# Splitting the constant loads into three semaphores, moving the later ones behind the statistics loads, and moving the output-weight split after the first batch's weight scaling

A Trainium2 kernel in raw Bass, reviewed for correctness before it was run.

## The reference

~~~python
import numpy as np
import jax
import jax.numpy as jnp
def _softmax(x, axis=-1):
    return jax.nn.softmax(x, axis=axis)
def _gelu(x):
    return jax.nn.gelu(x, approximate=True)
def _silu(x):
    return jax.nn.silu(x)
def _sigmoid(x):
    return jax.nn.sigmoid(x)
def _layernorm(x, axis=-1, eps=1e-5):
    m = jnp.mean(x, axis=axis, keepdims=True)
    v = jnp.var(x, axis=axis, keepdims=True)
    return (x - m) / jnp.sqrt(v + eps)
def _scatter_add(tgt, idx, src, axis=0):
    return tgt.at[idx].add(src)
def _segment_sum(src, seg, n):
    return jax.ops.segment_sum(src, seg, n)
kernel_name = 'mk_conv_preact_d1_conv_nhwc256_5d8b51'
def setup_inputs(seed: int = 0):
    np.random.seed(seed)
    _w = jnp.asarray
    def _rec_inputs():
        import jax
        import jax.numpy as jnp
        _gk = jax.random.key(seed)
        x = -0.0003929 + 0.9999 * jax.random.normal(jax.random.fold_in(_gk, 1), (2, 128, 256, 256), jnp.float32)
        return x
    x = _rec_inputs()
    def _L0_conv_setup():
        import jax, jax.numpy as jnp
        import numpy as np
        NUM_HEADS = 4
        key = jax.random.key(seed)
        ks = jax.random.split(key, 5)
        B, T, F, C = (2, 128, 256, 256)
        s = 1.0 / np.sqrt(C)
        return {'x': jax.random.normal(ks[0], (B, T, F, C), jnp.float32), 'w_in': jax.random.normal(ks[1], (3 * C, C), jnp.float32) * s, 'b_in': jax.random.normal(ks[2], (3 * C,), jnp.float32) * 0.01, 'w_out': jax.random.normal(ks[3], (C, C), jnp.float32) * s, 'b_out': jax.random.normal(ks[4], (C,), jnp.float32) * 0.01, 'band': 16}
    _L0_conv_all = _L0_conv_setup()
    _L0_conv_in = {k: v for k, v in _L0_conv_all.items() if k in ('w_in', 'b_in', 'w_out', 'b_out', )}
    del _L0_conv_all
    return {
        "x": x,
        "L0_conv_w_in": _L0_conv_in["w_in"],
        "L0_conv_b_in": _L0_conv_in["b_in"],
        "L0_conv_w_out": _L0_conv_in["w_out"],
        "L0_conv_b_out": _L0_conv_in["b_out"],
    }
def reference(x, L0_conv_w_in, L0_conv_b_in, L0_conv_w_out, L0_conv_b_out):
    import jax
    import jax.numpy as jnp
    def _L0_conv_ref(x, w_in, b_in, w_out, b_out, band):
        import jax, jax.numpy as jnp
        import numpy as np
        NUM_HEADS = 4
        B, T, F, C = x.shape
        H = NUM_HEADS
        D = C // H
        x2 = x.reshape(B * T, F, C)
        qkv = x2 @ w_in.T + b_in
        q, k, v = jnp.split(qkv, 3, axis=-1)
        def heads(t):
            return t.reshape(B * T, F, H, D).transpose(0, 2, 1, 3)
        q, k, v = (heads(q), heads(k), heads(v))
        scores = jnp.einsum('bhid,bhjd->bhij', q, k) / jnp.sqrt(jnp.asarray(D, x.dtype))
        i = jnp.arange(F)[:, None]
        j = jnp.arange(F)[None, :]
        keep = jnp.abs(i - j) <= band
        scores = jnp.where(keep, scores, -jnp.inf)
        attn = jax.nn.softmax(scores, axis=-1)
        out = jnp.einsum('bhij,bhjd->bhid', attn, v)
        out = out.transpose(0, 2, 1, 3).reshape(B * T, F, C)
        y = out @ w_out.T + b_out
        return y.reshape(B, T, F, C)
    def _gn(v, G=32, eps=1e-5):
        B_, H_, W_, C_ = v.shape
        g = v.reshape(B_, H_, W_, G, C_ // G)
        m = jnp.mean(g, axis=(1, 2, 4), keepdims=True)
        s = jnp.var(g, axis=(1, 2, 4), keepdims=True)
        return ((g - m) / jnp.sqrt(s + eps)).reshape(v.shape)
    def _ln_c(v, eps=1e-6):
        m = jnp.mean(v, axis=-1, keepdims=True)
        s = jnp.var(v, axis=-1, keepdims=True)
        return (v - m) / jnp.sqrt(s + eps)
    def _ln_t(v, eps=1e-5):
        m = jnp.mean(v, axis=-1, keepdims=True)
        s = jnp.var(v, axis=-1, keepdims=True)
        return (v - m) / jnp.sqrt(s + eps)
    def _to_tokens(v):
        B_, H_, W_, C_ = v.shape
        return v.reshape(B_, H_ * W_, C_)
    def _from_tokens(t, like):
        return t.reshape(like.shape)
    x = x + _L0_conv_ref(_gn(x), L0_conv_w_in, L0_conv_b_in, L0_conv_w_out, L0_conv_b_out, 16)
    return x
_drawn_inputs = setup_inputs
def setup_inputs(seed=0):
    import zlib
    import numpy as np
    out = dict(_drawn_inputs(seed))
    spreads = {}
    factors = {'L0_conv_b_in': 4.876, 'L0_conv_b_out': 6.043}
    for name, (base, spread) in spreads.items():
        noise = np.random.default_rng([zlib.crc32(name.encode()), seed]).standard_normal(out[name].shape)
        drawn = base * np.exp(spread * noise) if base else spread * noise
        out[name] = jnp.asarray(drawn.astype(out[name].dtype))
    for name, factor in factors.items():
        out[name] = (out[name] * factor).astype(out[name].dtype)
    return out
~~~

## The kernel before

This version passed the check below.

~~~python
from contextlib import ExitStack
import numpy as np
import concourse.bass as bass
from concourse import mybir
from concourse.alu_op_type import AluOpType as ALU
F32 = mybir.dt.float32
F32R = mybir.dt.float32r
ACT = mybir.ActivationFunctionType
AX_X = mybir.AxisListType.X
P = 128
HEADS = 4
BAND = 16
GROUPS = 32
EPS = 1e-5
MASKED = -1e30
QB = 32
KB = 64
XRING = 4
STAT_RING = 4
CHUNK = 4
def block_order(seq):
    wide = seq // KB
    even = [(KB * a + BAND, KB * a, 2 * a + 1) for a in range(wide)]
    odd = [((KB * a - BAND) % seq, (KB * a - QB) % seq, 2 * a) for a in range(wide)]
    return even + odd
def constants(seq):
    mask = np.full((P, seq // QB, KB), MASKED, np.float32)
    for blk, (q0, k0, _) in enumerate(block_order(seq)):
        q = (q0 + np.arange(QB)) % seq
        k = (k0 + np.arange(KB)) % seq
        keep = np.abs(q[:, None] - k[None, :]) <= BAND
        mask[:, blk][np.tile(keep, (HEADS, 1))] = 0.0
    unit = np.eye(P, dtype=np.float32)
    size = 2 * P // GROUPS
    average = np.kron(np.eye(P // size, dtype=np.float32), np.full((size, size), 1.0 / size, np.float32))
    spread = np.kron(np.eye(GROUPS, dtype=np.float32), np.ones((1, size), np.float32))
    return mask.reshape(P, -1), unit, average, spread
class Row:
    def __init__(self, fixed, turn=None):
        self.fixed, self.turn = fixed, turn
    def __add__(self, n):
        return Row(self.fixed + n, self.turn)
    def __sub__(self, n):
        return self + -n
    def over(self, n):
        if self.turn is None:
            return self.fixed // n
        return self.turn * (XRING // n) + self.fixed // n
    def slot(self, n):
        return self.fixed % n
    def counts(self, per_row=1):
        return (self.over(1) + 1) * per_row
def banded_attention(nc, x, w_in_t, w_out_t, b_in_c, b_out_r, mask_d, unit_d, average_d, spread_d, out):
    B, R, SEQ, C = x.shape
    D = C // HEADS
    KH = C // P
    TT = SEQ // P
    NB = SEQ // QB
    W3 = 3 * C
    ROWS = B * R
    QSCALE = float(D) ** -0.5
    assert (B, HEADS * QB, KH, TT, D, KB) == (2, P, 2, 2, 64, 2 * QB) and 2 * BAND == QB
    HALO = BAND
    BLOCKS = block_order(SEQ)
    GS = C // GROUPS
    LEAD = CHUNK
    EARLY = 2
    LOOP0, LOOP0_END = EARLY, R - 10
    LOOP1, LOOP1_END = R, ROWS - XRING
    GATHER = R - LEAD - EARLY
    EIGHTHS = {GATHER - 3: (0,), GATHER - 2: (1,), GATHER - 1: (2,), GATHER: (3, 4), GATHER + 1: (5, 6, 7)}
    MEET, SPREAD, SCALE = GATHER + 2, GATHER + 3, GATHER + 4
    assert (LOOP0_END - LOOP0) % XRING == 0 and (LOOP1_END - LOOP1) % XRING == 0
    assert LOOP0_END <= GATHER - 3 and CHUNK == XRING == 4 and R % (CHUNK * STAT_RING) == 0
    x_rows = x.rearrange("b r (t p) c -> p (b r) t c", p=P)
    x_chunks = x.rearrange("b r s c -> (b r s) c").rearrange("(n p j) c -> p n j c", p=P, j=CHUNK * TT)
    out_rows = out.rearrange("b r (t p) c -> p (b r) t c", p=P)
    with ExitStack() as ctx:
        def sb(name, shape, dt=F32):
            return ctx.enter_context(nc.sbuf_tensor(name, shape, dt))
        def psum(name, shape):
            return ctx.enter_context(nc.psum_tensor(name, shape, F32))
        def sem(name):
            return ctx.enter_context(nc.semaphore(name))
        unit = sb("unit", [P, P])
        average = sb("average", [P, P])
        spread = sb("spread", [GROUPS, C])
        lanes_mean = sb("lanes_mean", [P, P])
        mask = sb("mask", [P, NB * KB])
        b_in = sb("b_in", [P, W3 // P])
        bq = sb("bq", [P, KH])
        b_out = sb("b_out", [P, C])
        w_in = sb("w_in", [P, KH, W3])
        w_out = sb("w_out", [P, KH, C])
        w_scaled = sb("w_scaled", [P, KH, W3])
        w_hi = [sb(f"w_hi{b}", [P, KH, W3], F32R) for b in range(B)]
        w_lo = [sb(f"w_lo{b}", [P, KH, W3], F32R) for b in range(B)]
        wo_hi = sb("wo_hi", [P, KH, C], F32R)
        wo_lo = sb("wo_lo", [P, KH, C], F32R)
        stat_x = sb("stat_x", [P, STAT_RING, CHUNK * TT, C])
        moments = sb("moments", [P, KH, R // 2, 6])
        nat_x = sb("nat_x", [P, KH, CHUNK * TT, P])
        nat_moments = sb("nat_moments", [P, GROUPS, R // CHUNK, 6])
        nat_stat = sb("nat_stat", [P, GROUPS, 2])
        nat_off = sb("nat_off", [P, GROUPS])
        nat_cols = sb("nat_cols", [GROUPS, 2])
        stat = sb("stat", [P, KH, 2])
        neg_mean = [sb(f"neg_mean{b}", [P, KH]) for b in range(B)]
        rstd = sb("rstd", [P, KH])
        t1 = sb("t1", [P, KH])
        t2 = sb("t2", [P, KH])
        scrap = sb("scrap", [P, 1])
        xr = sb("xr", [P, XRING, TT, C])
        res = sb("res", [P, XRING, TT, C])
        xT = sb("xT", [P, 2, 2, KH, HALO + SEQ], F32R)
        q_sb = sb("q_sb", [P, KH, NB, 2, QB])
        k_sb = sb("k_sb", [P, KH, SEQ])
        v_even = sb("v_even", [P, 2, TT, C])
        v_odd = sb("v_odd", [P, 2, TT, C])
        score = sb("score", [P, NB, KB])
        peak = sb("peak", [P, NB])
        prob = sb("prob", [P, NB * KB])
        probT = sb("probT", [P, 4, HEADS, 2, QB])
        total = sb("total", [P, NB])
        oT = sb("oT", [P, 2, KH, SEQ + HALO], F32R)
        ps_x = psum("ps_x", [P, KH, SEQ])
        ps_qk = psum("ps_qk", [P, 4, SEQ])
        ps_v = psum("ps_v", [P, TT, C])
        ps_s = psum("ps_s", [P, NB, KB])
        ps_p = psum("ps_p", [P, 4, P])
        ps_o = psum("ps_o", [P, KH, SEQ])
        ps_y = psum("ps_y", [P, TT, C])
        stat_banks = [ps_x[:].rearrange("p a b -> p (a b)"), ps_v[:].rearrange("p a b -> p (a b)"),
                      ps_qk[:, 0:2].rearrange("p a b -> p (a b)"), ps_qk[:, 2:4].rearrange("p a b -> p (a b)")]
        ps_small = ps_p[:].rearrange("p a b -> p (a b)")
        consts_in = sem("consts_in")
        stat_in = [sem(f"stat_in{i}") for i in range(STAT_RING)]
        stat_turned = sem("stat_turned")
        stat_taken = sem("stat_taken")
        nat_in = [sem(f"nat_in{i}") for i in range(KH)]
        nat_taken = sem("nat_taken")
        fin_dve = sem("fin_dve")
        fin_pe = sem("fin_pe")
        fin_act = sem("fin_act")
        table_back = sem("table_back")
        w_made = sem("w_made")
        zeros_set = sem("zeros_set")
        bq_made = sem("bq_made")
        pe_idle = sem("pe_idle")
        pool_idle = sem("pool_idle")
        x_in = [sem(f"x_in{i}") for i in range(2)]
        x_turned = sem("x_turned")
        xhi_made = sem("xhi_made")
        xlo_made = sem("xlo_made")
        res_made = sem("res_made")
        qk_done = sem("qk_done")
        qk_kept = sem("qk_kept")
        x_wrapped = sem("x_wrapped")
        v_done = sem("v_done")
        v_kept = sem("v_kept")
        v_moved = [sem(f"v_moved{i}") for i in range(2)]
        s_done = sem("s_done")
        s_masked = sem("s_masked")
        peak_found = sem("peak_found")
        s_shifted = sem("s_shifted")
        exp_done = sem("exp_done")
        total_made = sem("total_made")
        total_inverted = sem("total_inverted")
        p_made = sem("p_made")
        p_turned = sem("p_turned")
        p_kept = sem("p_kept")
        o_done = sem("o_done")
        ohi_made = sem("ohi_made")
        olo_made = sem("olo_made")
        halo_made = sem("halo_made")
        y_done = sem("y_done")
        y_kept = sem("y_kept")
        y_out = [sem(f"y_out{i}") for i in range(XRING)]
        CONSTS = 8
        MEANS, VARIANCES, DEVIATIONS = (3, 21), (7, 22), (11, 26)
        W_PARTS = [slice(C, 2 * C), slice(0, C), slice(2 * C, W3)]
        QK_STEPS = 3 * KH
        block = ctx.enter_context(nc.Block())
        def main(eng, step):
            def quarters(t):
                if t.turn is None and t.fixed < EARLY:
                    return [t + t.fixed + LEAD, t + t.fixed + LEAD + 1]
                if t.turn is not None or t.fixed < GATHER:
                    return [t + EARLY + LEAD]
                return []
            for t in range(LOOP0):
                step(Row(t), 0, quarters(Row(t)))
            with eng.Fori(0, (LOOP0_END - LOOP0) // XRING) as turn:
                for k in range(XRING):
                    t = Row(LOOP0 + k, turn)
                    step(t, 0, quarters(t))
            for t in range(LOOP0_END, R):
                step(Row(t), 0, quarters(Row(t)))
            with eng.Fori(0, (LOOP1_END - LOOP1) // XRING) as turn:
                for k in range(XRING):
                    step(Row(LOOP1 + k, turn), 1, [])
            for t in range(LOOP1_END, ROWS):
                step(Row(t), 1, [])
        def at_step(t, n):
            return t.turn is None and t.fixed == n
        def stand_alone(eng, idle, row):
            if row.turn is not None:
                eng.sem_inc(idle, 1)
        def exists(row):
            return row.turn is not None or 0 <= row.fixed < ROWS
        def batch_of(row, b):
            return row.fixed // R if row.turn is None else b
        def later(row):
            return row.turn is not None or row.fixed >= 0
        @block.sync
        def _(sp):
            for dst, src in ((unit, unit_d), (average, average_d), (mask, mask_d), (b_in, b_in_c),
                             (b_out, b_out_r), (spread, spread_d)):
                sp.dma_start(dst[:], src).then_inc(consts_in, 16)
            sp.dma_start(w_in[:], w_in_t.rearrange("(k p) n -> p k n", p=P)).then_inc(consts_in, 16)
            sp.dma_start(w_out[:], w_out_t.rearrange("(k p) n -> p k n", p=P)).then_inc(consts_in, 16)
            def load_stat(place, turn_no, wait):
                if wait is not None:
                    sp.wait_ge(stat_turned, wait)
                sp.dma_start(stat_x[:, place:place + 1], x_chunks[:, bass.ds(turn_no, 1)]).then_inc(stat_in[place], 16)
            for n in range(STAT_RING):
                load_stat(n, n, None)
            with sp.Fori(0, R // CHUNK // STAT_RING - 1) as turn:
                for n in range(STAT_RING):
                    load_stat(n, turn * STAT_RING + STAT_RING + n, turn * (4 * STAT_RING) + 4 * (n + 1))
            def load_x(row):
                if row.turn is not None or row.fixed >= XRING:
                    sp.wait_ge(x_turned, (row - XRING + 1).counts())
                    sp.wait_ge(res_made, (row - XRING + 1).counts())
                at = row.slot(XRING)
                sp.dma_start(xr[:, at:at + 2], x_rows[:, bass.ds(row.over(1), 2)]).then_inc(
                    x_in[row.slot(XRING) // 2], 16)
            def load_nat(chunk, k):
                sp.dma_start(nat_x[:, k:k + 1], x_chunks[:, bass.ds(chunk + R // CHUNK, 1), :, P * k:P * (k + 1)]
                             ).then_inc(nat_in[k], 16)
            def next_nat(quarter):
                if quarter.slot(2) == 1 and (quarter.turn is not None or quarter.fixed + CHUNK < R):
                    sp.wait_ge(nat_taken, quarter.counts())
                    load_nat(quarter.over(CHUNK) + 1, quarter.slot(CHUNK) // 2)
            load_x(Row(0))
            load_x(Row(2))
            for k in range(KH):
                load_nat(0, k)
            for n in range(LEAD):
                next_nat(Row(n))
            def step(t, b, quarters):
                if t.fixed % 2 == 0 and exists(t + XRING):
                    load_x(t + XRING)
                if exists(t - 1):
                    store(t - 1)
                if exists(t + 1):
                    move_v(t + 1)
                for quarter in quarters:
                    next_nat(quarter)
            def store(row):
                sp.wait_ge(y_kept, row.counts())
                at = row.slot(XRING)
                sp.dma_start(out_rows[:, bass.ds(row.over(1), 1)], res[:, at:at + 1]).then_inc(y_out[at], 16)
            def move_v(row):
                sp.wait_ge(v_kept, row.counts())
                if later(row - 2):
                    sp.wait_ge(o_done, (row - 2).counts())
                h = row.slot(2)
                sp.dma_start(v_odd[QB:P, h], v_even[0:P - QB, h]).then_inc(v_moved[h], 16)
                sp.dma_start(v_odd[0:QB, h, 0], v_even[P - QB:P, h, TT - 1]).then_inc(v_moved[h], 16)
                sp.dma_start(v_odd[0:QB, h, 1], v_even[P - QB:P, h, 0]).then_inc(v_moved[h], 16)
            move_v(Row(0))
            main(sp, step)
            store(Row(ROWS - 1))
            for at in range(XRING):
                sp.wait_ge(y_out[at], 16 * (ROWS // XRING))
        @block.tensor
        def _(pe):
            def mm(o, l, r, start=True, stop=True):
                return pe.matmul(o, l, r, start=start, stop=stop)
            pe.wait_ge(consts_in, 16 * CONSTS)
            def turn_chunk(n, before):
                for bank in range(4):
                    k, u = bank // 2, bank % 2
                    if before is not None:
                        pe.wait_ge(stat_taken, before - 4 + bank + 1)
                    for j in range(4):
                        last = pe.transpose(stat_banks[bank][:, P * j:P * (j + 1)],
                                            stat_x[:, n, 4 * u + j, P * k:P * (k + 1)], unit[:])
                    last.then_inc(stat_turned, 1)
            for n in range(STAT_RING):
                pe.wait_ge(stat_in[n], 16)
                turn_chunk(n, 4 * n if n else None)
            with pe.Fori(0, R // CHUNK // STAT_RING - 1) as turn:
                for n in range(STAT_RING):
                    pe.wait_ge(stat_in[n], turn * 16 + 32)
                    turn_chunk(n, turn * (4 * STAT_RING) + 4 * (STAT_RING + n))
            def average_groups():
                pe.wait_ge(fin_dve, 2)
                mm(ps_small[:, 0:2 * KH], average[:], stat[:].rearrange("p a b -> p (a b)")).then_inc(fin_pe, 1)
                pe.wait_ge(fin_dve, 5)
                mm(ps_small[:, 8:8 + KH], average[:], t2[:]).then_inc(fin_pe, 1)
            def average_lanes(t):
                if at_step(t, MEET):
                    pe.wait_ge(fin_dve, 15)
                    mm(ps_small[:, 0:GROUPS], lanes_mean[:], nat_stat[:, :, 0])
                    mm(ps_small[0:GROUPS, 64:65], nat_stat[:, :, 0], lanes_mean[:, 0:1]).then_inc(fin_pe, 1)
                if at_step(t, SPREAD):
                    pe.wait_ge(fin_dve, 19)
                    mm(ps_small[0:GROUPS, 0:1], nat_off[:], lanes_mean[:, 0:1]).then_inc(fin_pe, 1)
            def spread_groups(t):
                if at_step(t, SPREAD):
                    pe.wait_ge(fin_dve, 20)
                    for k in range(KH):
                        last = mm(ps_small[:, 8 + 2 * k:10 + 2 * k], spread[:, P * k:P * (k + 1)], nat_cols[:])
                    last.then_inc(fin_pe, 1)
            def turn_x(row):
                pe.wait_ge(x_in[row.slot(XRING) // 2], (row.over(XRING) + 1) * 16)
                if later(row - 1):
                    pe.wait_ge(xlo_made, (row - 1).counts(KH))
                elif at_step(row, 0):
                    pe.wait_ge(stat_taken, 4 * (R // CHUNK) - 3)
                for k in range(KH):
                    for t in range(TT):
                        last = pe.transpose(ps_x[:, k, P * t:P * (t + 1)],
                                            xr[:, row.slot(XRING), t, P * k:P * (k + 1)], unit[:])
                last.then_inc(x_turned, 1)
            def three(o, l_hi, l_lo, r_hi, r_lo, k):
                mm(o, l_hi, r_hi, start=k == 0, stop=False)
                mm(o, l_hi, r_lo, start=False, stop=False)
                return mm(o, l_lo, r_hi, start=False, stop=k == KH - 1)
            def weights_split(row, b, n):
                if row.turn is None and row.fixed % R == 0:
                    pe.wait_ge(fin_dve, DEVIATIONS[b] + n)
            def project_k(row, b):
                weights_split(row, b, 1)
                pe.wait_ge(xlo_made, row.counts(KH))
                if later(row - 1):
                    pe.wait_ge(qk_kept, (row - 1).over(1) * QK_STEPS + KH)
                turned_product(row, b, (KH, KH + 1), slice(HALO, HALO + SEQ))
            def project_q(row, b):
                weights_split(row, b, 2)
                pe.wait_ge(x_wrapped, row.counts())
                if later(row - 1):
                    pe.wait_ge(qk_kept, (row - 1).counts(QK_STEPS))
                turned_product(row, b, range(KH), slice(0, SEQ))
            def turned_product(row, b, parts, tokens):
                h = row.slot(2)
                for m in parts:
                    cols = slice(P * m, P * (m + 1))
                    for k in range(KH):
                        last = three(ps_qk[:, m], w_hi[b][:, k, cols], w_lo[b][:, k, cols],
                                     xT[:, h, 0, k, tokens], xT[:, h, 1, k, tokens], k)
                    last.then_inc(qk_done, 1)
            def project_v(row, b):
                h = row.slot(2)
                weights_split(row, b, 3)
                if later(row - 1):
                    pe.wait_ge(v_kept, (row - 1).counts())
                for t in range(TT):
                    cols = slice(HALO + P * t, HALO + P * (t + 1))
                    for k in range(KH):
                        last = three(ps_v[:, t], xT[:, h, 0, k, cols], xT[:, h, 1, k, cols],
                                     w_hi[b][:, k, 2 * C:], w_lo[b][:, k, 2 * C:], k)
                last.then_inc(v_done, 1)
            def window(ap, start, size):
                if start + size <= SEQ:
                    return ap[:, start:start + size]
                n = SEQ - start
                assert n * 2 == size
                return ap.rearrange("p (a b) -> p a b", b=n)[:, ::-(SEQ // n - 1)]
            def scores(row):
                pe.wait_ge(qk_kept, row.counts(QK_STEPS))
                if later(row - 1):
                    pe.wait_ge(s_masked, (row - 1).counts())
                stand_alone(pe, pe_idle, row)
                for blk, (_, k0, place) in enumerate(BLOCKS):
                    for two in range(KH):
                        last = mm(ps_s[2 * QB * two:2 * QB * (two + 1), blk],
                                  q_sb[:, two, place].rearrange("p a b -> p (a b)"),
                                  window(k_sb[:, two], k0, KB))
                last.then_inc(s_done, 1)
            def turn_p(row):
                pe.wait_ge(p_made, row.counts())
                if later(row - 1):
                    pe.wait_ge(p_kept, (row - 1).counts(2))
                if at_step(row, MEET):
                    pe.wait_ge(fin_dve, 17)
                if at_step(row, SPREAD):
                    pe.wait_ge(fin_dve, VARIANCES[1])
                for i in range(4):
                    last = pe.transpose(ps_p[:, i], prob[:, P * i:P * (i + 1)], unit[:])
                last.then_inc(p_turned, 1)
            def weigh_v(row):
                half = row.slot(2)
                pe.wait_ge(p_kept, row.counts(2))
                pe.wait_ge(v_moved[half], (row.over(2) + 1) * 48)
                if later(row - 1):
                    pe.wait_ge(olo_made, (row - 1).counts(KH))
                stand_alone(pe, pe_idle, row)
                for i in range(4):
                    v, odd = (v_even, 1) if i < 2 else (v_odd, 0)
                    pair = slice(2 * (i % 2), 2 * (i % 2) + 2)
                    for h in range(HEADS):
                        o = ps_o[D * (h % 2):D * (h % 2 + 1), h // 2].rearrange("p (a u q) -> p a u q", u=2, q=QB)
                        last = mm(o[:, pair, odd], v[:, half, i % 2, D * h:D * (h + 1)], probT[:, i, h])
                last.then_inc(o_done, 1)
            def project_out(row):
                pe.wait_ge(halo_made, row.counts())
                if later(row - 1):
                    pe.wait_ge(y_kept, (row - 1).counts())
                for t in range(TT):
                    cols = slice(HALO + P * t, HALO + P * (t + 1))
                    for k in range(KH):
                        last = three(ps_y[:, t], oT[:, 0, k, cols], oT[:, 1, k, cols],
                                     wo_hi[:, k], wo_lo[:, k], k)
                last.then_inc(y_done, 1)
            turn_x(Row(0))
            average_groups()
            turn_x(Row(1))
            project_k(Row(0), 0)
            project_q(Row(0), 0)
            project_v(Row(0), 0)
            def step(t, b, quarters):
                scores(t)
                if later(t - 1):
                    weigh_v(t - 1)
                average_lanes(t)
                if exists(t + 1):
                    project_k(t + 1, batch_of(t + 1, b))
                    project_q(t + 1, batch_of(t + 1, b))
                if exists(t + 2):
                    turn_x(t + 2)
                spread_groups(t)
                if later(t - 1):
                    project_out(t - 1)
                turn_p(t)
                if exists(t + 1):
                    project_v(t + 1, batch_of(t + 1, b))
            main(pe, step)
            weigh_v(Row(ROWS - 1))
            project_out(Row(ROWS - 1))
        @block.scalar
        def _(act):
            def deviations(b):
                act.wait_ge(fin_dve, VARIANCES[b])
                act.activation(rstd[:], t1[:], ACT.Sqrt).then_inc(fin_act, 1)
            def bring_table():
                act.activation(scrap[:], b_in[:, 0:1], ACT.Exp).then_inc(table_back, 1)
            def split_w(b, n):
                act.wait_ge(w_made, 3 * b + n + 1)
                act.activation(w_hi[b][:, :, W_PARTS[n]], w_scaled[:, :, W_PARTS[n]], ACT.Identity).then_inc(fin_act, 1)
            def x_high(row, b):
                if row.turn is None and row.fixed % R == 0:
                    act.wait_ge(fin_dve, MEANS[b])
                act.wait_ge(x_turned, row.counts())
                if later(row - 2):
                    act.wait_ge(v_done, (row - 2).counts())
                for k in range(KH):
                    act.activation(xT[:, row.slot(2), 0, k, HALO:], ps_x[:, k], ACT.Identity,
                                   bias=neg_mean[b][:, k:k + 1]).then_inc(xhi_made, 1)
            def keep_k(row):
                act.wait_ge(qk_done, row.over(1) * 4 + KH)
                if later(row - 1):
                    act.wait_ge(s_done, (row - 1).counts())
                for m in range(KH):
                    act.activation(k_sb[:, m], ps_qk[:, KH + m], ACT.Identity,
                                   bias=b_in[:, KH + m:KH + m + 1]).then_inc(qk_kept, 1)
            def keep_q(row, m):
                act.wait_ge(qk_done, row.counts(4))
                for h in range(2):
                    lanes = slice(D * h, D * (h + 1))
                    act.activation(q_sb[lanes, m, :, h], ps_qk[lanes, m].rearrange("p (a b) -> p a b", b=QB),
                                   ACT.Identity, bias=bq[lanes, m:m + 1], scale=QSCALE).then_inc(qk_kept, 1)
            def keep_v(row):
                half = row.slot(2)
                act.wait_ge(v_done, row.counts())
                if later(row - 2):
                    act.wait_ge(o_done, (row - 2).counts())
                    act.wait_ge(v_moved[half], (row.over(2)) * 48)
                act.activation(v_even[:, half], ps_v[:], ACT.Identity).then_inc(v_kept, 1)
            def exponent(row):
                act.wait_ge(s_shifted, row.counts())
                if later(row - 1):
                    act.wait_ge(p_turned, (row - 1).counts())
                act.activation(prob[:], score[:].rearrange("p a b -> p (a b)"), ACT.Exp).then_inc(exp_done, 1)
            def keep_p(row):
                act.wait_ge(p_turned, row.counts())
                if later(row - 1):
                    act.wait_ge(o_done, (row - 1).counts())
                for c in range(2):
                    lanes = slice(KB * c, KB * (c + 1))
                    act.activation(probT[lanes, :, :, c], ps_p[lanes].rearrange("p i (h q) -> p i h q", q=QB),
                                   ACT.Identity).then_inc(p_kept, 1)
            def o_high(row):
                act.wait_ge(o_done, row.counts())
                if later(row - 1):
                    act.wait_ge(y_done, (row - 1).counts())
                for k in range(KH):
                    act.activation(oT[:, 0, k, 0:SEQ], ps_o[:, k], ACT.Identity,
                                   bias=b_in[:, 2 * KH + k:2 * KH + k + 1]).then_inc(ohi_made, 1)
            act.wait_ge(consts_in, 16 * CONSTS)
            act.wait_ge(zeros_set, 3)
            act.activation(bq[:], b_in[:, 0:KH], ACT.Identity, scale=QSCALE).then_inc(bq_made, 1)
            act.wait_ge(bq_made, 1)
            for k in range(KH):
                act.activation(wo_hi[:, k], w_out[:, k], ACT.Identity).then_inc(fin_act, 1)
            x_high(Row(0), 0)
            deviations(0)
            split_w(0, 0)
            split_w(0, 1)
            x_high(Row(1), 0)
            split_w(0, 2)
            bring_table()
            keep_k(Row(0))
            for m in range(KH):
                keep_q(Row(0), m)
            keep_v(Row(0))
            def step(t, b, quarters):
                if later(t - 1):
                    o_high(t - 1)
                exponent(t)
                if exists(t + 1):
                    keep_k(t + 1)
                    keep_q(t + 1, 0)
                if exists(t + 2):
                    x_high(t + 2, batch_of(t + 2, b))
                if exists(t + 1):
                    keep_q(t + 1, 1)
                keep_p(t)
                if exists(t + 1):
                    keep_v(t + 1)
                if at_step(t, SPREAD):
                    deviations(1)
                    bring_table()
                if at_step(t, SCALE):
                    for n in range(3):
                        split_w(1, n)
            main(act, step)
            o_high(Row(ROWS - 1))
        @block.gpsimd
        def _(pool):
            pool.memset(lanes_mean[:], 1.0 / P).then_inc(zeros_set, 1)
            pool.memset(q_sb[:], 0.0).then_inc(zeros_set, 1)
            pool.memset(probT[:], 0.0).then_inc(zeros_set, 1)
            pool.wait_ge(consts_in, 16 * CONSTS)
            def residual(row):
                pool.wait_ge(x_in[row.slot(XRING) // 2], (row.over(XRING) + 1) * 16)
                at = row.slot(XRING)
                if later(row - XRING):
                    pool.wait_ge(y_out[at], row.over(XRING) * 16)
                pool.tensor_tensor(res[:, at], xr[:, at], b_out[:].unsqueeze(1).broadcast_to([P, TT, C]),
                                   ALU.add).then_inc(res_made, 1)
            def halo(row):
                pool.wait_ge(olo_made, row.counts(KH))
                stand_alone(pool, pool_idle, row)
                pool.tensor_copy(oT[:, :, :, SEQ:SEQ + HALO], oT[:, :, :, 0:HALO]).then_inc(halo_made, 1)
            def wrap_x(row):
                pool.wait_ge(xlo_made, row.counts(KH))
                stand_alone(pool, pool_idle, row)
                h = row.slot(2)
                pool.tensor_copy(xT[:, h, :, :, 0:HALO], xT[:, h, :, :, SEQ:SEQ + HALO]).then_inc(x_wrapped, 1)
            residual(Row(0))
            wrap_x(Row(0))
            residual(Row(1))
            def step(t, b, quarters):
                if exists(t + 1):
                    wrap_x(t + 1)
                if later(t - 1):
                    halo(t - 1)
                if exists(t + 2):
                    residual(t + 2)
            main(pool, step)
            halo(Row(ROWS - 1))
        @block.vector
        def _(dve):
            def take_stats(bank, k, pair_no):
                return dve.bn_stats(moments[:, k, bass.ds(pair_no, 1)].rearrange("p a s -> p (a s)"), bank)
            def take_quarter(quarter):
                n = quarter.slot(CHUNK)
                dve.wait_ge(nat_in[n // 2], (quarter.over(CHUNK) + 1) * 16)
                for j in range(GROUPS // 4):
                    at = (GROUPS // 4 * (n % 2) + j) * GS
                    last = dve.bn_stats(nat_moments[:, GROUPS // 4 * n + j, bass.ds(quarter.over(CHUNK), 1)]
                                        .rearrange("p a s -> p (a s)"), nat_x[:, n // 2, :, at:at + GS])
                last.then_inc(nat_taken, 1)
            def then(count, ins):
                ins.then_inc(fin_dve, 1)
                dve.wait_ge(fin_dve, count)
            def gather(t):
                if t.turn is None:
                    for u in EIGHTHS.get(t.fixed, ()):
                        if u % 2 == 0:
                            dve.wait_ge(nat_taken, R - 3 + u // 2)
                        for g in range(GROUPS // 8 * u, GROUPS // 8 * (u + 1)):
                            last = dve.bn_aggr(nat_stat[:, g], nat_moments[:, g].rearrange("p a s -> p (a s)"))
                        if u == 7:
                            last.then_inc(fin_dve, 1)
            def meet(t):
                if at_step(t, MEET):
                    dve.wait_ge(fin_pe, 3)
                    then(16, dve.tensor_copy(nat_cols[:, 0:1], ps_small[0:GROUPS, 64:65]))
                    then(17, dve.tensor_tensor(nat_off[:], nat_stat[:, :, 0], ps_small[:, 0:GROUPS], ALU.subtract))
                    then(18, dve.tensor_tensor(nat_off[:], nat_off[:], nat_off[:], ALU.mult))
                    then(19, dve.tensor_tensor(nat_off[:], nat_off[:], nat_stat[:, :, 1], ALU.add))
                if at_step(t, SPREAD):
                    dve.wait_ge(fin_pe, 4)
                    then(20, dve.tensor_copy(nat_cols[:, 1:2], ps_small[0:GROUPS, 0:1]))
            def take_channels(t):
                if at_step(t, SPREAD):
                    dve.wait_ge(fin_pe, 5)
                    both = ps_small[:, 8:8 + 2 * KH].rearrange("p (k a) -> p k a", a=2)
                    then(21, dve.tensor_scalar(neg_mean[1][:], both[:, :, 0], -1.0, None, ALU.mult))
                    then(22, dve.tensor_scalar(t1[:], both[:, :, 1], EPS, None, ALU.add))
            def finish_turned():
                dve.wait_ge(stat_taken, 4 * (R // CHUNK))
                for k in range(KH):
                    then(1 + k, dve.bn_aggr(stat[:, k], moments[:, k].rearrange("p a s -> p (a s)")))
                dve.wait_ge(fin_pe, 1)
                g = ps_small[:, 0:2 * KH].rearrange("p (a b) -> p a b", b=2)
                then(3, dve.tensor_scalar(neg_mean[0][:], g[:, :, 0], -1.0, None, ALU.mult))
                then(4, dve.tensor_tensor(t1[:], stat[:, :, 0], neg_mean[0][:], ALU.add))
                then(5, dve.tensor_tensor(t2[:], t1[:], t1[:], ALU.mult))
                dve.wait_ge(fin_pe, 2)
                then(6, dve.tensor_scalar(t1[:], g[:, :, 1], EPS, None, ALU.add))
                then(7, dve.tensor_tensor(t1[:], ps_small[:, 8:8 + KH], t1[:], ALU.add))
            def invert(b):
                n = VARIANCES[b]
                dve.wait_ge(fin_act, KH + 4 * b + 1)
                then(n + 1, dve.reciprocal(rstd[:], rstd[:]))
                then(n + 2, dve.scalar_tensor_tensor(out=t2[:], in0=rstd[:], scalar=-0.5, in1=rstd[:],
                                                     op0=ALU.mult, op1=ALU.mult))
                then(n + 3, dve.tensor_tensor(t2[:], t2[:], t1[:], ALU.mult))
                then(n + 4, dve.scalar_tensor_tensor(out=rstd[:], in0=t2[:], scalar=1.5, in1=rstd[:],
                                                     op0=ALU.add, op1=ALU.mult))
            def scale_w(b, n):
                for k in range(KH):
                    last = dve.tensor_scalar(w_scaled[:, k, W_PARTS[n]], w_in[:, k, W_PARTS[n]],
                                             rstd[:, k:k + 1], None, ALU.mult)
                last.then_inc(w_made, 1)
            def low_w(b, n):
                dve.wait_ge(fin_act, KH + 4 * b + n + 2)
                part = W_PARTS[n]
                dve.tensor_tensor(w_lo[b][:, :, part], w_scaled[:, :, part], w_hi[b][:, :, part].bitcast(F32),
                                  ALU.subtract).then_inc(fin_dve, 1)
            def x_low(row, b):
                dve.wait_ge(xhi_made, row.counts(KH))
                for k in range(KH):
                    dve.scalar_tensor_tensor(out=xT[:, row.slot(2), 1, k, HALO:], in0=ps_x[:, k],
                                             scalar=neg_mean[b][:, k:k + 1],
                                             in1=xT[:, row.slot(2), 0, k, HALO:].bitcast(F32),
                                             op0=ALU.add, op1=ALU.subtract).then_inc(xlo_made, 1)
            def mask_scores(row):
                dve.wait_ge(s_done, row.counts())
                if later(row - 1):
                    dve.wait_ge(exp_done, (row - 1).counts())
                dve.tensor_tensor(score[:], ps_s[:], mask[:].rearrange("p (a b) -> p a b", b=KB),
                                  ALU.add).then_inc(s_masked, 1)
            def find_peaks(row):
                dve.wait_ge(s_masked, row.counts())
                dve.tensor_reduce(peak[:], score[:], AX_X, ALU.max).then_inc(peak_found, 1)
            def shift_scores(row):
                dve.wait_ge(peak_found, row.counts())
                dve.tensor_tensor(score[:], score[:], peak[:].unsqueeze(2).broadcast_to([P, NB, KB]),
                                  ALU.subtract).then_inc(s_shifted, 1)
            def o_low(row):
                dve.wait_ge(ohi_made, row.counts(KH))
                for k in range(KH):
                    dve.scalar_tensor_tensor(out=oT[:, 1, k, 0:SEQ], in0=ps_o[:, k],
                                             scalar=b_in[:, 2 * KH + k:2 * KH + k + 1],
                                             in1=oT[:, 0, k, 0:SEQ].bitcast(F32),
                                             op0=ALU.add, op1=ALU.subtract).then_inc(olo_made, 1)
            def keep_y(row):
                dve.wait_ge(y_done, row.counts())
                dve.wait_ge(res_made, row.counts())
                at = row.slot(XRING)
                dve.tensor_tensor(res[:, at], ps_y[:], res[:, at], ALU.add).then_inc(y_kept, 1)
            def sum_exps(row):
                dve.wait_ge(exp_done, row.counts())
                dve.tensor_reduce(total[:], prob[:].rearrange("p (a b) -> p a b", b=KB), AX_X,
                                  ALU.add).then_inc(total_made, 1)
                dve.wait_ge(total_made, row.counts())
                dve.reciprocal(total[:], total[:]).then_inc(total_inverted, 1)
            def divide_exps(row):
                dve.wait_ge(total_inverted, row.counts())
                p = prob[:].rearrange("p (a b) -> p a b", b=KB)
                dve.tensor_tensor(p, p, total[:].unsqueeze(2).broadcast_to([P, NB, KB]),
                                  ALU.mult).then_inc(p_made, 1)
            dve.wait_ge(consts_in, 16 * CONSTS)
            for k in range(KH):
                dve.wait_ge(fin_act, k + 1)
                dve.tensor_tensor(wo_lo[:, k], w_out[:, k], wo_hi[:, k].bitcast(F32), ALU.subtract)
            with dve.Fori(0, R // CHUNK // STAT_RING) as turn:
                for n in range(STAT_RING):
                    for bank in range(4):
                        k, u = bank // 2, bank % 2
                        dve.wait_ge(stat_turned, turn * (4 * STAT_RING) + 4 * n + bank + 1)
                        take_stats(stat_banks[bank], k, turn * (2 * STAT_RING) + 2 * n + u).then_inc(stat_taken, 1)
            finish_turned()
            x_low(Row(0), 0)
            invert(0)
            scale_w(0, 0)
            scale_w(0, 1)
            low_w(0, 0)
            scale_w(0, 2)
            low_w(0, 1)
            low_w(0, 2)
            x_low(Row(1), 0)
            for n in range(LEAD):
                take_quarter(Row(n))
            def step(t, b, quarters):
                mask_scores(t)
                find_peaks(t)
                shift_scores(t)
                meet(t)
                if later(t - 1):
                    o_low(t - 1)
                sum_exps(t)
                divide_exps(t)
                take_channels(t)
                if exists(t + 2):
                    x_low(t + 2, batch_of(t + 2, b))
                if later(t - 1):
                    keep_y(t - 1)
                for quarter in quarters:
                    take_quarter(quarter)
                gather(t)
                if at_step(t, SCALE):
                    for n in range(3):
                        scale_w(1, n)
                if at_step(t, SPREAD):
                    invert(1)
                if at_step(t, SCALE):
                    for n in range(3):
                        low_w(1, n)
            main(dve, step)
            o_low(Row(ROWS - 1))
            keep_y(Row(ROWS - 1))
def kernel(**inputs):
    import concourse.bacc as bacc
    from concourse.bass_utils import run_bass_kernel_spmd
    x = np.ascontiguousarray(inputs["x"])
    b_in, b_out = np.asarray(inputs["L0_conv_b_in"]), np.asarray(inputs["L0_conv_b_out"])
    mask, unit, average, spread = constants(x.shape[2])
    arrays = {
        "x": x,
        "w_in_t": np.ascontiguousarray(np.asarray(inputs["L0_conv_w_in"]).T),
        "w_out_t": np.ascontiguousarray(np.asarray(inputs["L0_conv_w_out"]).T),
        "b_in_c": np.ascontiguousarray(b_in.reshape(-1, P).T),
        "b_out_r": np.ascontiguousarray(np.broadcast_to(b_out, (P, b_out.size))),
        "mask": mask, "unit": unit, "average": average, "spread": spread,
    }
    nc = bacc.Bacc("TRN2", target_bir_lowering=False, num_devices=1)
    args = [nc.dram_tensor(f"in_{n}", a.shape, mybir.dt.from_np(a.dtype), kind="ExternalInput").ap()
            for n, a in arrays.items()]
    out = nc.dram_tensor("out", x.shape, F32, kind="ExternalOutput").ap()
    banded_attention(nc, *args, out)
    r = run_bass_kernel_spmd(nc, [{f"in_{n}": a for n, a in arrays.items()}], core_ids=[0])
    return r.results[0]["out"]
~~~

## The change

The statistics pass over the first batch needs none of `w_in`, the mask, `b_out` and `w_out`, so only the other four loads should hold up the start. `w_in` is loaded after the first pair of rows. The mask, `b_out` and `w_out` come after the second pair, each group with its own semaphore. The hi/lo split of `w_out` moves from the head of the scalar and vector programs to just before the row pipeline, with `wo_high_made` and `wo_split` ordering it, so `fin_act` counts only the deviations and the `w_in` splits.

~~~diff
--- before.py
+++ after.py
@@ -132,9 +132,11 @@
         ps_y = psum("ps_y", [P, TT, C])
         stat_banks = [ps_x[:].rearrange("p a b -> p (a b)"), ps_v[:].rearrange("p a b -> p (a b)"),
                       ps_qk[:, 0:2].rearrange("p a b -> p (a b)"), ps_qk[:, 2:4].rearrange("p a b -> p (a b)")]
         ps_small = ps_p[:].rearrange("p a b -> p (a b)")
-        consts_in = sem("consts_in")
+        first_in = sem("first_in")
+        w_in_here = sem("w_in_here")
+        late_in = sem("late_in")
         stat_in = [sem(f"stat_in{i}") for i in range(STAT_RING)]
         stat_turned = sem("stat_turned")
         stat_taken = sem("stat_taken")
         nat_in = [sem(f"nat_in{i}") for i in range(KH)]
@@ -144,8 +146,10 @@
         fin_act = sem("fin_act")
         table_back = sem("table_back")
         w_made = sem("w_made")
         zeros_set = sem("zeros_set")
+        wo_high_made = sem("wo_high_made")
+        wo_split = sem("wo_split")
         bq_made = sem("bq_made")
         pe_idle = sem("pe_idle")
         pool_idle = sem("pool_idle")
         x_in = [sem(f"x_in{i}") for i in range(2)]
@@ -175,9 +179,9 @@
         halo_made = sem("halo_made")
         y_done = sem("y_done")
         y_kept = sem("y_kept")
         y_out = [sem(f"y_out{i}") for i in range(XRING)]
-        CONSTS = 8
+        FIRST, LATE = 4, 3
         MEANS, VARIANCES, DEVIATIONS = (3, 21), (7, 22), (11, 26)
         W_PARTS = [slice(C, 2 * C), slice(0, C), slice(2 * C, W3)]
         QK_STEPS = 3 * KH
         block = ctx.enter_context(nc.Block())
@@ -213,13 +217,10 @@
         def later(row):
             return row.turn is not None or row.fixed >= 0
         @block.sync
         def _(sp):
-            for dst, src in ((unit, unit_d), (average, average_d), (mask, mask_d), (b_in, b_in_c),
-                             (b_out, b_out_r), (spread, spread_d)):
-                sp.dma_start(dst[:], src).then_inc(consts_in, 16)
-            sp.dma_start(w_in[:], w_in_t.rearrange("(k p) n -> p k n", p=P)).then_inc(consts_in, 16)
-            sp.dma_start(w_out[:], w_out_t.rearrange("(k p) n -> p k n", p=P)).then_inc(consts_in, 16)
+            for dst, src in ((unit, unit_d), (average, average_d), (b_in, b_in_c), (spread, spread_d)):
+                sp.dma_start(dst[:], src).then_inc(first_in, 16)
             def load_stat(place, turn_no, wait):
                 if wait is not None:
                     sp.wait_ge(stat_turned, wait)
                 sp.dma_start(stat_x[:, place:place + 1], x_chunks[:, bass.ds(turn_no, 1)]).then_inc(stat_in[place], 16)
@@ -242,9 +243,13 @@
                 if quarter.slot(2) == 1 and (quarter.turn is not None or quarter.fixed + CHUNK < R):
                     sp.wait_ge(nat_taken, quarter.counts())
                     load_nat(quarter.over(CHUNK) + 1, quarter.slot(CHUNK) // 2)
             load_x(Row(0))
+            sp.dma_start(w_in[:], w_in_t.rearrange("(k p) n -> p k n", p=P)).then_inc(w_in_here, 16)
             load_x(Row(2))
+            for dst, src in ((mask[:], mask_d), (b_out[:], b_out_r),
+                             (w_out[:], w_out_t.rearrange("(k p) n -> p k n", p=P))):
+                sp.dma_start(dst, src).then_inc(late_in, 16)
             for k in range(KH):
                 load_nat(0, k)
             for n in range(LEAD):
                 next_nat(Row(n))
@@ -277,9 +282,9 @@
         @block.tensor
         def _(pe):
             def mm(o, l, r, start=True, stop=True):
                 return pe.matmul(o, l, r, start=start, stop=stop)
-            pe.wait_ge(consts_in, 16 * CONSTS)
+            pe.wait_ge(first_in, 16 * FIRST)
             def turn_chunk(n, before):
                 for bank in range(4):
                     k, u = bank // 2, bank % 2
                     if before is not None:
@@ -405,8 +410,10 @@
                         o = ps_o[D * (h % 2):D * (h % 2 + 1), h // 2].rearrange("p (a u q) -> p a u q", u=2, q=QB)
                         last = mm(o[:, pair, odd], v[:, half, i % 2, D * h:D * (h + 1)], probT[:, i, h])
                 last.then_inc(o_done, 1)
             def project_out(row):
+                if at_step(row, 0):
+                    pe.wait_ge(wo_split, KH)
                 pe.wait_ge(halo_made, row.counts())
                 if later(row - 1):
                     pe.wait_ge(y_kept, (row - 1).counts())
                 for t in range(TT):
@@ -498,21 +505,22 @@
                     act.wait_ge(y_done, (row - 1).counts())
                 for k in range(KH):
                     act.activation(oT[:, 0, k, 0:SEQ], ps_o[:, k], ACT.Identity,
                                    bias=b_in[:, 2 * KH + k:2 * KH + k + 1]).then_inc(ohi_made, 1)
-            act.wait_ge(consts_in, 16 * CONSTS)
+            act.wait_ge(first_in, 16 * FIRST)
             act.wait_ge(zeros_set, 3)
             act.activation(bq[:], b_in[:, 0:KH], ACT.Identity, scale=QSCALE).then_inc(bq_made, 1)
             act.wait_ge(bq_made, 1)
-            for k in range(KH):
-                act.activation(wo_hi[:, k], w_out[:, k], ACT.Identity).then_inc(fin_act, 1)
             x_high(Row(0), 0)
             deviations(0)
             split_w(0, 0)
             split_w(0, 1)
             x_high(Row(1), 0)
             split_w(0, 2)
             bring_table()
+            act.wait_ge(late_in, 16 * LATE)
+            for k in range(KH):
+                act.activation(wo_hi[:, k], w_out[:, k], ACT.Identity).then_inc(wo_high_made, 1)
             keep_k(Row(0))
             for m in range(KH):
                 keep_q(Row(0), m)
             keep_v(Row(0))
@@ -542,9 +550,9 @@
         def _(pool):
             pool.memset(lanes_mean[:], 1.0 / P).then_inc(zeros_set, 1)
             pool.memset(q_sb[:], 0.0).then_inc(zeros_set, 1)
             pool.memset(probT[:], 0.0).then_inc(zeros_set, 1)
-            pool.wait_ge(consts_in, 16 * CONSTS)
+            pool.wait_ge(late_in, 16 * LATE)
             def residual(row):
                 pool.wait_ge(x_in[row.slot(XRING) // 2], (row.over(XRING) + 1) * 16)
                 at = row.slot(XRING)
                 if later(row - XRING):
@@ -625,9 +633,9 @@
                 then(6, dve.tensor_scalar(t1[:], g[:, :, 1], EPS, None, ALU.add))
                 then(7, dve.tensor_tensor(t1[:], ps_small[:, 8:8 + KH], t1[:], ALU.add))
             def invert(b):
                 n = VARIANCES[b]
-                dve.wait_ge(fin_act, KH + 4 * b + 1)
+                dve.wait_ge(fin_act, 4 * b + 1)
                 then(n + 1, dve.reciprocal(rstd[:], rstd[:]))
                 then(n + 2, dve.scalar_tensor_tensor(out=t2[:], in0=rstd[:], scalar=-0.5, in1=rstd[:],
                                                      op0=ALU.mult, op1=ALU.mult))
                 then(n + 3, dve.tensor_tensor(t2[:], t2[:], t1[:], ALU.mult))
@@ -638,9 +646,9 @@
                     last = dve.tensor_scalar(w_scaled[:, k, W_PARTS[n]], w_in[:, k, W_PARTS[n]],
                                              rstd[:, k:k + 1], None, ALU.mult)
                 last.then_inc(w_made, 1)
             def low_w(b, n):
-                dve.wait_ge(fin_act, KH + 4 * b + n + 2)
+                dve.wait_ge(fin_act, 4 * b + n + 2)
                 part = W_PARTS[n]
                 dve.tensor_tensor(w_lo[b][:, :, part], w_scaled[:, :, part], w_hi[b][:, :, part].bitcast(F32),
                                   ALU.subtract).then_inc(fin_dve, 1)
             def x_low(row, b):
@@ -685,12 +693,8 @@
                 dve.wait_ge(total_inverted, row.counts())
                 p = prob[:].rearrange("p (a b) -> p a b", b=KB)
                 dve.tensor_tensor(p, p, total[:].unsqueeze(2).broadcast_to([P, NB, KB]),
                                   ALU.mult).then_inc(p_made, 1)
-            dve.wait_ge(consts_in, 16 * CONSTS)
-            for k in range(KH):
-                dve.wait_ge(fin_act, k + 1)
-                dve.tensor_tensor(wo_lo[:, k], w_out[:, k], wo_hi[:, k].bitcast(F32), ALU.subtract)
             with dve.Fori(0, R // CHUNK // STAT_RING) as turn:
                 for n in range(STAT_RING):
                     for bank in range(4):
                         k, u = bank // 2, bank % 2
@@ -698,15 +702,21 @@
                         take_stats(stat_banks[bank], k, turn * (2 * STAT_RING) + 2 * n + u).then_inc(stat_taken, 1)
             finish_turned()
             x_low(Row(0), 0)
             invert(0)
+            dve.wait_ge(w_in_here, 16)
             scale_w(0, 0)
             scale_w(0, 1)
             low_w(0, 0)
             scale_w(0, 2)
             low_w(0, 1)
             low_w(0, 2)
             x_low(Row(1), 0)
+            dve.wait_ge(late_in, 16 * LATE)
+            for k in range(KH):
+                dve.wait_ge(wo_high_made, k + 1)
+                dve.tensor_tensor(wo_lo[:, k], w_out[:, k], wo_hi[:, k].bitcast(F32),
+                                  ALU.subtract).then_inc(wo_split, 1)
             for n in range(LEAD):
                 take_quarter(Row(n))
             def step(t, b, quarters):
                 mask_scores(t)
~~~

## The check

The check is the build for the chip, then a run in the instruction-level simulator with its race detector on. The run must end, and the outputs must be finite and agree with the reference within bounds. The ways it can end:

A. it passes
B. a data race: two accesses to the same memory (SBUF, PSUM or DRAM) that nothing orders, a PSUM bank conflict among them
C. a semaphore race: a wait that different increments can meet, or an increment or clear that is not ordered with a wait and can change what the wait sees
D. deadlock or hang: instructions wait on each other for ever, whether the build finds the cycle, the simulator stops, or the run times out
E. NaN or inf turns up in an output or on the way
F. wrong values: finite, but they differ from the reference by more than the check allows
G. a read of memory that was never written or still holds another tile's data, or an access out of bounds
H. the build refuses the kernel: no space, an operand or instruction that the hardware rules do not allow, or a check of the builder such as low-precision accumulation
I. the chip stops the program with an error

## The review, before the run

**Constants and their readers.** Each moved buffer needs a wait that covers its new load.
- `unit`, `average` and `spread` are read only by the tensor engine, behind `pe.wait_ge(first_in, 16 * FIRST)`. Four DMAs at 16 make 64, and the wait asks for the full total.
- `b_in` is read by the scalar engine behind the same wait. The vector engine reads it in `o_low` with no direct wait. It gets there through `stat_turned`, which the tensor engine raises only after its `first_in` wait. The old version already relied on indirect chains such as `y_out` to `res_made` to `keep_y`.
- `w_in` is read only in `scale_w`, and `dve.wait_ge(w_in_here, 16)` precedes the first call.
- `mask` and `w_out` on the vector engine, `w_out` on the scalar engine and `b_out` on Pool all sit behind `late_in >= 48`. Three DMAs supply exactly that, so no partial count is waited on.

No use of `consts_in` or `CONSTS` remains.

**`fin_act` renumbering.** The two `wo_hi` increments left this semaphore. Batch 0 now gives deviations 1 and splits 2, 3, 4. Batch 1 gives 5 and 6, 7, 8. `invert` waits for `4 * b + 1`, which is 1 and 5. `low_w` waits for `4 * b + n + 2`, which is 2 to 4 and 6 to 8. Nothing else waits on `fin_act`.

**`fin_dve`.** The `wo_lo` instructions increment `wo_split`, not `fin_dve`. The fixed numbers still hold: 7 after `finish_turned`, 11 after `invert(0)`, 12 to 14 for `low_w`, 15 for `gather`, and on to 29.

**`wo_hi` and `wo_lo`.** The scalar engine writes `wo_hi[:, k]`. The vector engine waits for `wo_high_made >= k + 1`, and the tensor engine waits for `wo_split >= 2`. That last wait covers both `wo_lo` writes and, through the vector engine, both `wo_hi` writes.

The wait is guarded by `at_step(row, 0)`. `LOOP0` is 2, so `project_out(Row(0))` is emitted in the unrolled step 1 with `turn` None. The guard therefore fires once, before the first use. Later rows follow in program order, and neither buffer is rewritten.

**Deadlock; this order deserves the least trust.**
- The sync engine issues the late loads after its statistics loop. That loop waits only on `stat_turned`, which needs `first_in`, `stat_in` and `stat_taken`. None of these depends on Pool or on a late constant.
- `load_x(Row(0))` and `load_x(Row(2))` have no waits, because `fixed < XRING`.
- The first blocking wait after them is `nat_taken >= 2` in `next_nat(Row(1))`. By then every late load has been issued.
- The scalar engine reaches its `late_in` wait after `split_w(0, 2)`, which needs `w_made` 3. The vector engine supplies that before its own `late_in` wait.
- `low_w(0, 2)` needs `fin_act` 4, raised before the scalar engine's `late_in` wait. `x_low(Row(1))` needs `x_high(Row(1))`, which also comes before it.
- The tensor engine's `turn_x(Row(1))` needs only `xlo_made` 2 and `x_in[0]`.
- Pool's first result behind its `late_in` wait that the others need is `x_wrapped`, for `project_q(Row(0))`. Its `late_in` wait is satisfied by then. `zeros_set` is raised before that wait.

No cycle appears.

**PSUM.** The statistics banks alias `ps_x`, `ps_v` and `ps_qk`. Their ordering through `stat_taken` and `fin_dve` is untouched. The moved instructions touch only SBUF.

**Builder and resources.** There are about 56 semaphores, no new SBUF, and the same DMA shapes as before. The new waits are immediates outside loops. The vector program now opens with a `Fori`, whose body and trip count are unchanged.

**Numerics.** Values and operations are the same. `Identity` after `bring_table()` raises no table concern: the Trainium skill's "ScalarE: Activation LUTs" says cheap functions such as identity are in every set, and `keep_k` already ran in that state.

Chances: A 94%, B 1.5%, C 1%, D 1.5%, E 0.3%, F 0.5%, G 0.5%, H 0.5%, I 0.2%.

Forecast: A.

## The result

The version passed the check.

## Why

The version before the change passed the same check, so the new risk is in three places: the new load order, the renumbered `fin_act`, and the moved `w_out` split.

**Load order against the statistics loop.** In the sync program the late loads come after `with sp.Fori(0, R // CHUNK // STAT_RING - 1) as turn:`. That loop waits for `stat_turned` at 4, 8 and so on. The tensor engine's second `turn_chunk` waits for `stat_taken >= 1`, which the vector engine supplies. The vector engine now enters its statistics loop with no constant wait, so the chain moves.

Had the vector engine waited for `late_in` at its head, where `consts_in` stood, it would have stood before its first `stat_taken`. `stat_turned` would then have stopped at 4, the sync engine would have stood at its wait for 8, and the late loads further down would never have been issued: a deadlock (not run).

The late loads also have a latest place. `next_nat(Row(1))` waits for `nat_taken >= 2`. In the vector program `take_quarter` comes after `dve.wait_ge(late_in, 16 * LATE)`. The late loads are issued before `next_nat`; placed after it, they would have closed a cycle (not run).

**Full counts.** Four loads increment `first_in` and the wait asks for 64. Three increment `late_in` and the waits ask for 48. `w_in_here` has one load and a wait for 16. No wait can be met by only some of its loads.

**`fin_act`.** Batch 0 gives 1 for the deviations and 2 to 4 for the splits; batch 1 gives 5 and 6 to 8. The waits `4 * b + 1` and `4 * b + n + 2` match.

With `KH` left in `invert`, batch 0 would wait for 3. Only 1 can arrive, because `split_w(0, 0)` needs `w_made` from `scale_w`, which follows `invert(0)` in the vector program. That hangs (not run). With the moved `wo_hi` still counted on `fin_act`, its increments would be 5 and 6, and the wait for 5 in `invert(1)` could pass before the second Sqrt (not run).

**`fin_dve`.** `wo_lo` now comes after `low_w(0, 2)`, which brings this count to 14. It increments `wo_split` instead. On `fin_dve` its two increments would have taken the count to 16, and `average_lanes`, which waits for 15, could have read `nat_stat` before `gather` finished (not run).

**The split itself.** The vector engine waits for `wo_high_made` at 1, then 2. The tensor engine waits for `wo_split >= 2` in `project_out(Row(0))`, issued from the unrolled `step(Row(1))`, where `turn` is None, so `at_step(row, 0)` holds. `project_out` also waits for `halo_made`, which follows `o_low`, later in the vector program than `wo_lo`. The `wo_split` wait may therefore be redundant; a version without it was not run.

The evidence is one pass and a passing predecessor. It does not show which waits are necessary, or whether the start became faster.

## On a chip

No run on a chip is shown, so the real arrival times of the reordered loads, and any gain at the start, stay open. The Trainium skill's "DMA: Bandwidth & Descriptors" says that all issued DMAs share the same 16 engines and interleave; the code orders every reader of a moved constant by a full semaphore count, directly or through another engine, and not by arrival time.

## The review in hindsight

The forecast was right. The deciding step was the deadlock trace: the sync loop before the late loads needs only `first_in`, `stat_in` and `stat_taken`, "None of these depends on Pool or on a late constant", and the first blocking wait after the loads is `nat_taken >= 2`. That shows that nothing before the late loads on the sync engine waits for them, and that they are issued before the first wait that depends on them.

The recounts of `fin_act` and `fin_dve` closed the other main risk with numbers.

One further point, not a fault: the review presents `wo_split` as the ordering for `wo_hi` and `wo_lo`, without noting that `halo_made` already follows the split through `olo_made` and the vector program's order. This does not affect the result.

## What to carry to other kernels

When a load moves behind a loop on its issuing engine, follow what that loop waits for, and check that no engine feeding it waits for the moved load first. When increments leave a shared counting semaphore or move along it, recount every later absolute wait over every batch. Where several DMAs that can be in flight together share one semaphore, wait for their full total: the Trainium skill's "DMA: Bandwidth & Descriptors" explains that a partial value does not tell which bytes have landed.
